# A change to a kernel

A Trainium2 kernel in raw Bass. Each change is traced through the code before it is run; then its result is given, and at the end why.

## The inputs

From the reference program:

~~~python
kernel_name = 'mk_adj_preln_d2_adj_r2_c84d4b'
_drawn_inputs = setup_inputs
def setup_inputs(seed: int=0):
    np.random.seed(seed)
    _w = jnp.asarray
    def _rec_inputs():
        import jax
        import jax.numpy as jnp
        _gk = jax.random.key(seed)
        x = -9.806e-05 + 1 * jax.random.normal(jax.random.fold_in(_gk, 1), (4096, 128), jnp.float32)
        _a = jax.random.bernoulli(jax.random.fold_in(_gk, 2), 0.00390625, (4096, 4096))
        _a = jnp.logical_or(_a, jnp.swapaxes(_a, -1, -2))
        _a = jnp.logical_or(_a, jnp.eye(4096, dtype=bool))
        _af = _a.astype(jnp.float32)
        _af = _af * jax.random.uniform(jax.random.fold_in(_gk, 3), (4096, 4096), jnp.float32, 0.05, 1)
        adj = _af
        return (x, adj)
    x, adj = _rec_inputs()
    def _L0_gnn_setup():
        import jax, jax.numpy as jnp
        import numpy as np
        def _lap_mul(A, x):
            d = 1.0 / jnp.sqrt(jnp.sum(A, axis=-1))
            return d[:, None] * (A @ (d[:, None] * x))
        key = jax.random.key(seed)
        k1, k2, k3, k4, k5, k6 = jax.random.split(key, 6)
        N, D_IN, D_OUT = (2048, 128, 128)
        x = jax.random.normal(k1, (N, D_IN), dtype=jnp.float32)
        A = jax.random.uniform(k2, (N, N), dtype=jnp.float32)
        s1 = 1.0 / np.sqrt(D_IN)
        W1 = jax.random.uniform(k3, (D_IN, D_OUT), minval=-s1, maxval=s1, dtype=jnp.float32)
        b1 = jax.random.uniform(k4, (D_OUT,), minval=-s1, maxval=s1, dtype=jnp.float32)
        W2 = jax.random.uniform(k5, (D_IN, D_OUT), minval=-s1, maxval=s1, dtype=jnp.float32)
        b2 = jax.random.uniform(k6, (D_OUT,), minval=-s1, maxval=s1, dtype=jnp.float32)
        return {'x': x, 'A': A, 'W1': W1, 'b1': b1, 'W2': W2, 'b2': b2, 'sigma': 1, 'k': 4}
    _L0_gnn_all = _L0_gnn_setup()
    _L0_gnn_in = {k: v for k, v in _L0_gnn_all.items() if k in ('W1', 'b1', 'W2', 'b2')}
    del _L0_gnn_all
    def _L1_gnn_setup():
        import jax, jax.numpy as jnp
        import numpy as np
        N = 8192
        F_IN = 128
        F_OUT = 128
        key = jax.random.key(seed)
        k1, k2, k3, k4 = jax.random.split(key, 4)
        x = jax.random.normal(k1, (N, F_IN), dtype=jnp.float32)
        adj = jax.random.uniform(k2, (N, N), dtype=jnp.float32)
        bound = 1.0 / np.sqrt(2 * F_IN)
        W = jax.random.uniform(k3, (F_OUT, 2 * F_IN), minval=-bound, maxval=bound, dtype=jnp.float32)
        b = jax.random.uniform(k4, (F_OUT,), minval=-bound, maxval=bound, dtype=jnp.float32)
        return {'x': x, 'adj': adj, 'W': W, 'b': b}
    _L1_gnn_all = _L1_gnn_setup()
    _L1_gnn_in = {k: v for k, v in _L1_gnn_all.items() if k in ('W', 'b')}
    del _L1_gnn_all
    return {'x': x, 'adj': adj, 'L0_gnn_W1': _L0_gnn_in['W1'], 'L0_gnn_b1': _L0_gnn_in['b1'], 'L0_gnn_W2': _L0_gnn_in['W2'], 'L0_gnn_b2': _L0_gnn_in['b2'], 'L1_gnn_W': _L1_gnn_in['W'], 'L1_gnn_b': _L1_gnn_in['b']}
def setup_inputs(seed=0):
    import zlib
    import numpy as np
    out = dict(_drawn_inputs(seed))
    spreads = {}
    factors = {'L0_gnn_W1': 5.883, 'L0_gnn_b1': 8.0, 'L1_gnn_b': 5.22}
    for name, (base, spread) in spreads.items():
        noise = np.random.default_rng([zlib.crc32(name.encode()), seed]).standard_normal(out[name].shape)
        drawn = base * np.exp(spread * noise) if base else spread * noise
        out[name] = jnp.asarray(drawn.astype(out[name].dtype))
    for name, factor in factors.items():
        out[name] = (out[name] * factor).astype(out[name].dtype)
    return out
~~~

## The kernel

This version passes the check below. Parts that the changes do not touch are left out, as marked.

~~~python
from contextlib import ExitStack
import concourse.bass as bass
from concourse import mybir
F32 = mybir.dt.float32
F32R = mybir.dt.float32r
U32 = mybir.dt.uint32
ACT = mybir.ActivationFunctionType
ALU = mybir.AluOpType
AX_X = mybir.AxisListType.X
N = 4096
F = 128
P = 128
QD = 4
R = 32
TILES = N // P
U = 4
GROUPS = TILES // U
GI = U * P
UNIT_COLS = U * R
CHUNK_UNITS = 2
CHUNK_COLS = CHUNK_UNITS * UNIT_COLS
CHUNKS = GROUPS // CHUNK_UNITS
SLOTS = 4
TSLOTS = 4
TOPK = 4
SPREAD = 4
LN_EPS = 1e-5
DMA = 16
def gnn_kernel(nc, x, adj, W1, b1, W2, b2, W, b, out):
    x_v = x.rearrange("(a q u h s) f -> q a h s u f", a=CHUNKS, q=QD, u=U, h=2)
    out_v = out.rearrange("(a q u h s) f -> q h s a u f", a=CHUNKS, q=QD, u=U, h=2)
    adj_v = adj.rearrange("(a m h r) (c q k) -> q r a h m c k", a=CHUNKS, m=QD * U, h=2, c=CHUNKS, q=QD)
# ... lines 33 to 39 left out
    at = nc.dram_tensor("transposed", (GROUPS, GROUPS, P, U * GI), F32).ap()
    ctx = ExitStack()
    with ctx:
# ... lines 43 to 46 left out
        def rounded(name, of, shape, dt=F32R):
            return nc.alloc_sbuf_tensor_at(name, shape, dt, offset=places[of])
        def sem(name):
            return ctx.enter_context(nc.semaphore(name))
        araw = sb("araw", [P, SLOTS, U * QD, CHUNK_COLS])
        tr = sb("tr", [P, TSLOTS, U, GI])
        xs = sb("xs", [P, TILES, F])
        hs = sb("hs", [P, TILES, F])
        ys = sb("ys", [P, TILES, F])
        zt_hi = sb("zt_hi", [P, QD, TILES, R], F32R)
        zt_lo = sb("zt_lo", [P, QD, TILES, R], F32R)
        sq_rows = sb("sq_rows", [P, QD, TILES, R], F32R)
        araw_r = rounded("araw_r", "araw", [P, GROUPS, U, GI])
# ... lines 60 to 66 stand in the diff
        zs_hi = sb("zs_hi", [P, 2, P], F32R)
        zs_lo = sb("zs_lo", [P, 2, P], F32R)
        w1s = sb("w1s", [F, F])
        w2s = sb("w2s", [F, F])
        ws_t = sb("ws_t", [F, F])
        wn_t = sb("wn_t", [F, F])
        bias = sb("bias", [P, F])
# ... lines 74 to 77 left out
        part = sb("part", [P, 2, CHUNKS, U * QD])
        deg = sb("deg", [P, TILES])
        dinv = sb("dinv", [P, TILES])
# ... lines 81 to 97 left out
        hs_g = hs[:].rearrange("p (u g) f -> p g u f", g=GROUPS)
        ys_g = ys[:].rearrange("p (u g) f -> p g u f", g=GROUPS)
        deg_g = deg[:].rearrange("p (u g) -> p g u", g=GROUPS)
        dinv_g = dinv[:].rearrange("p (u g) -> p g u", g=GROUPS)
        idx_even = idx[:].rearrange("p (i two) k -> p i two k", two=2)[:, :, 0]
        idx_g = idx[:].rearrange("p (u g) k -> p g u k", g=GROUPS)
        zt_hi_g = zt_hi[:].rearrange("p q (u g) s -> p g u q s", g=GROUPS)
        zt_lo_g = zt_lo[:].rearrange("p q (u g) s -> p g u q s", g=GROUPS)
        sq_rows_g = sq_rows[:].rearrange("p q (u g) s -> p g u q s", g=GROUPS)
        out_t_m = out_t[:].rearrange("p (u Q r) -> p Q u r", u=U, Q=QD)
        def by_block(flat):
            return flat.rearrange("p (Q u r) -> p Q u r", Q=QD, u=U)
        xs_m = [xs_g[:, g].rearrange("p u (Q r) -> p Q u r", r=R) for g in range(GROUPS)]
        stats = out_t[:, 2 * F:2 * F + TILES * 6].rearrange("p (t k) -> p t k", k=6)
        w_raw = out_t[:, 0:2 * F]
        keys = [araw[:, 2 + i].rearrange("p c k -> p (c k)") for i in range(2)]
        hw_sb = tr[:, 2:4].rearrange("p a b (c f) -> p (a b c) f", f=F)
        blocks, place, key_place, beyond, step = [
            z_st[:, i // 2].rearrange("p (h t k) -> p h t k", h=2, k=TOPK)[:, i % 2] for i in range(5)]
        step = step[:, :, 0:TOPK - 1]
        cand = t_st[:]
        cand_f = t_st[:].rearrange("p k f -> p (k f)")
        def wide(b):
            return b.rearrange("p q t s -> p (q t s)")
        gath = wide(zt_lo[:].bitcast(F32)).rearrange("p (i u k f) -> p i u k f", i=2, u=U, k=TOPK)
        y_hi, y_lo = [wide(b[:]).rearrange("p (t f) -> p t f", f=F) for b in (zt_hi, sq_rows)]
        h_hi, h_lo = ys_r[:], hs_r[:]
# ... lines 125 to 131 stand in the diff
        ps_z = ps[:, 2]
        ps_t = ps[:, 3]
        ps_q = ps[:, 4]
        ps_d = ps[:, 5]
        junk = [ps[:, 6], ps[:, 7]]
        x_in = sem("x_in")
        w_in = sem("w_in")
        bias_in = sem("bias_in")
        consts = sem("consts")
        const_st = sem("const_st")
        a_in = [sem(f"a_in{i}") for i in range(GROUPS)]
        at_out = [sem(f"at_out{i}") for i in range(UT)]
        u_used = sem("u_used")
# ... lines 145 to 152 stand in the diff
        deg_mm = sem("deg_mm")
        deg_done = sem("deg_done")
        sqrt_done = sem("sqrt_done")
        y_ready = sem("y_ready")
        var_ready = sem("var_ready")
        ln_ready = sem("ln_ready")
# ... lines 159 to 172 left out
        zl_done = sem("zl_done")
# ... lines 174 to 177 left out
        zs_ready = sem("zs_ready")
# ... lines 179 to 215 left out
        sd_done = sem("sd_done")
        h2_done = sem("h2_done")
        kept = sem("kept")
        xb_ready = sem("xb_ready")
        chained = sem("chained")
        junk_written = sem("junk_written")
# ... lines 222 to 255 stand in the diff
        CAND = TOPK * DMA
        GATHER = U * TOPK * DMA
        STORE = QD * DMA
        CONSTS = 1 + QD
        def act_sums(g, c):
            return c != CHUNKS - 1 and (c != 1 or g >= 5)
        consumed = []
        n_dve = n_act = 0
        for n, (g, c) in enumerate(part_a):
            n_act += act_sums(g, c)
            n_dve += not act_sums(g, c)
# ... lines 267 to 273 stand in the diff
            STAGE_A.append(max(ends[k] + 4, STAGE_A[-1] + 9))
        STAGE_B = [t + 4 for t in STAGE_A]
        STAGE_C = [t + 7 for t in STAGE_A]
        ADD = [t + LAG for t in ends]
# ... lines 278 to 286 stand in the diff
                eng.wait_ge(x_in, X_IN)
            eng.wait_ge(signal, value)
        def load_first(gp):
# ... lines 290 to 296 stand in the diff
                    for first in range(SPREAD):
                        for q in quarter_pair:
                            gp.dma_start(araw[R * q + first:R * q + R:SPREAD, c],
                                         adj_v[q, first:R:SPREAD, g // 2, g % 2, :, c]).then_inc(a_first_in[c], DMA)
        def flat(x3):
            return x3.rearrange("p u f -> p (u f)")
        @block.sync
        def _(sp):
            for q in range(QD):
                for g in range(GROUPS):
                    sp.dma_start(xs_g[R * q:R * q + R, g], x_v[q, g // 2, g % 2]).then_inc(x_in, DMA)
            sp.dma_start(w_raw, W).then_inc(w_in, DMA)
            sp.dma_start(w2s[:], W2).then_inc(w_in, DMA)
# ... lines 310 to 331 stand in the diff
                    g = sp.snap(g2 % GROUPS)
                    src = at[bass.ds(g, 1), j].rearrange("o p k -> (o p) k")
                else:
                    if g2 > 0:
                        sp.wait_ge(u_used, g2 * GROUPS + ((j if place is None else place) + 1 - GROUPS))
                    src = at[g2 % GROUPS, j]
# ... lines 338 to 345 stand in the diff
            for q in range(QD):
                for g in range(GROUPS):
                    sp.dma_start(xs_g[R * q:R * q + R, g], x_v[q, g // 2, g % 2]).then_inc(x_again, DMA)
            sp.wait_ge(z_done, GROUPS)
            sp.dma_start(bias[:], b2.partition_broadcast(P)).then_inc(bias_in, DMA)
            def keys_store(pair):
                for c in range(4):
                    if c == 0 and not (isinstance(pair, int) and pair == 0):
                        sp.wait_ge(cand_in, pair * CAND)
                    wait_alone(sp, key_ev, pair * 8 + (c + 1))
                    sp.dma_start(keys_lane[:, c * 1024:c * 1024 + 1024], keys[0][:, c * 1024:c * 1024 + 1024]).then_inc(keys_out, DMA)
            keys_store(0)
            sp.wait_ge(t_used, USED1)
            for p in range(2):
# ... lines 360 to 365 stand in the diff
                    load_unit(0, n * CHUNK_UNITS + half)
            with sp.Fori(1 + SLOTS // 2, TILES // 2) as pair:
                keys_store(pair)
            sp.wait_ge(x_b2, TILES // 2 - 1)
            sp.wait_ge(kept, 1)
            sp.dma_start(bias[:], b.partition_broadcast(P)).then_inc(bias_in, DMA)
# ... lines 372 to 379 left out
            for q in range(QD):
                sp.dma_start(table_v[q], hs[R * q:R * q + R]).then_inc(table_out, DMA)
            with sp.Fori(1, GROUPS) as g2:
                for j in range(GROUPS):
                    load_unit(g2, j)
            for j in range(GROUPS):
                load_unit(GROUPS, j)
            with sp.Fori(GROUPS + 1, 2 * GROUPS) as g2:
                for j in range(GROUPS):
                    load_unit(g2, j)
# ... lines 390 to 392 left out
        def _(gp):
# ... lines 394 to 396 left out
            fold_v = fold[:].rearrange("p (a b) -> p a b", b=R)
            for q in range(QD):
                gp.affine_select(out=fold_v, in_=fold_v, compare_op=ALU.not_equal, fill=1.0, base=-R * q,
                                 pattern=[[0, QD], [-1, R]], channel_multiplier=1).then_inc(consts, 1)
                gp.wait_ge(consts, 2 + q)
            def stage_tile(it, par):
                if not (isinstance(it, int) and it < 2):
                    gp.wait_ge(bank_mm, (it - 1) * 4)
                dst_h = zs_hi[:, par].rearrange("p (q s) -> p q s", s=R)
                dst_l = zs_lo[:, par].rearrange("p (q s) -> p q s", s=R)
                gp.tensor_copy(dst_h, zt_hi[:, :, bass.ds(it, 1), :].rearrange("p q o s -> p q (o s)")).then_inc(zs_ready, 1)
                gp.tensor_copy(dst_l, zt_lo[:, :, bass.ds(it, 1), :].rearrange("p q o s -> p q (o s)")).then_inc(zs_ready, 1)
# ... lines 409 to 420 left out
                        bounds_check=P * TILES - 1).then_inc(cand_in, DMA)
            def keep_top(it, par, pair):
                if par:
                    gp.wait_ge(max_done, pair + 1)
                else:
                    gp.wait_ge(cand_used, pair + 1)
# ... lines 427 to 432 stand in the diff
            def add_bias(pair):
                two = xs[:, bass.ds(pair * 2, 2), :]
                return gp.tensor_tensor(two, two, bias[:].unsqueeze(1).broadcast_to([P, 2, F]), ALU.add)
            gp.wait_ge(x_again, X_IN)
            gp.wait_ge(bias_in, 2 * DMA)
            with gp.Fori(1, TILES // 2) as pair:
# ... lines 439 to 444 left out
            add_bias(TILES // 2 - 1).then_inc(kept, 1)
# ... lines 446 to 455 left out
            decoded(gp.tensor_copy(place, idx_even))
            decoded(gp.tensor_scalar(blocks, blocks, float(F), None, ALU.mult))
            decoded(gp.tensor_tensor(step, blocks[:, :, 1:TOPK], blocks[:, :, 0:TOPK - 1], ALU.subtract))
            decoded(gp.tensor_scalar(step, step, -float(F), None, ALU.add))
            decoded(gp.tensor_tensor(key_place, place, blocks[:, :, 0:1].broadcast_to([P, TILES // 2, TOPK]), ALU.add))
            for i in range(1, TOPK):
                decoded(gp.tensor_scalar(beyond, place, float(F * i), None, ALU.is_ge))
                decoded(gp.tensor_tensor(beyond, beyond, step[:, :, i - 1:i].broadcast_to([P, TILES // 2, TOPK]), ALU.mult))
                decoded(gp.tensor_tensor(key_place, key_place, beyond, ALU.add))
            decoded(gp.tensor_copy(idx_even, key_place))
            def gather_group(g, i):
# ... lines 467 to 469 left out
                src = idx_g[:, g] if isinstance(g, int) else idx_g[:, bass.ds(g, 1)].rearrange("p o u k -> p (o u) k")
                gp.tensor_copy(idx_st[:, i].rearrange("p (u k) -> p u k", u=U), src).then_inc(idx_ready, 1)
# ... lines 472 to 478 left out
            def keep_h2(g):
# ... lines 480 to 484 left out
                gp.tensor_tensor(lo, z_st[:], hi.bitcast(F32), ALU.subtract).then_inc(kept, 1)
                x_g = xs_g[:, g] if isinstance(g, int) else xs_g[:, bass.ds(g, 1)].rearrange("p o u f -> p (o u) f")
                gp.tensor_tensor(x_g, x_g, bias[:].unsqueeze(1).broadcast_to([P, U, F]), ALU.add).then_inc(xb_ready, 1)
# ... lines 488 to 501 left out
        def _(act):
# ... lines 503 to 505 left out
            def normalize(g):
                for u in range(U):
                    t = GROUPS * u + g
                    act.activation(hs[:, t], xs[:, t], ACT.Relu, bias=negmr[:, t:t + 1], scale=tmp32[:, t:t + 1]).then_inc(h_done, 1)
# ... lines 510 to 514 left out
            def row_sums(g, c):
# ... lines 516 to 519 left out
                for m in range(QD * U):
                    if n_sums + m >= U:
                        act.wait_ge(junk_written, n_sums + m - U + 1)
                    act.activation(junk[(m // 2) % 2][:, m % 2 * CHUNK_COLS:(m % 2 + 1) * CHUNK_COLS], araw[:, c, m], ACT.Copy,
# ... lines 524 to 527 left out
            def ht_copy(g):
# ... lines 529 to 531 left out
                act.activation(flat(t_st[:]), ps_t, ACT.Copy).then_inc(ht_ev, 1)
            def hw_store(g):
                act.wait_ge(hw_mm, g + 1)
                if g >= 1:
                    act.wait_ge(z_out[(g - 1) % 2], ((g - 1) // 2 + 1) * QD * DMA)
                act.activation(flat(z_st[:]), ps_q, ACT.Copy).then_inc(hw_ev, 1)
                act.wait_ge(hw_ev, g + 1)
                for q in range(QD):
                    act.dma_start(hw_v[q, :, g], z_st[R * q:R * q + R]).then_inc(z_out[g % 2], DMA)
            def root(g):
# ... lines 542 to 548 stand in the diff
                if g >= 1:
                    keep_partial(g - 1)
                ht_copy(g)
                if act_sums(g, 1):
                    row_sums(g, 1)
                if g == 0:
                    normalize(1)
# ... lines 556 to 561 left out
            def finish_first(k):
                g = F1[k]
                act.wait_ge(zt_mm, k + 1)
                if k == 0:
                    for i in range(UT):
                        act.wait_ge(at_out[i], STORED[i])
# ... lines 568 to 570 left out
                act.activation(flat(t_st[:]), ps_t, ACT.Square).then_inc(zt_ev, 1)
# ... lines 572 to 576 left out
                act.activation(sq_rows_g[0:R, g], ps_q[0:R].rearrange("p (u q s) -> p u q s", u=U, q=QD), ACT.Copy).then_inc(qh_done, 1)
                act.wait_ge(sq_done, k + 1)
                act.activation(flat(z_st[R:2 * R]).bitcast(F32R), ps_q[R:2 * R], ACT.Copy).then_inc(qh_done, 1)
# ... lines 580 to 594 left out
            act.wait_ge(t_used, USED1)
            for par in range(2):
                leave(par, par, 0)
            with act.Fori(1, TILES // 2) as pair:
                for par in range(2):
                    leave(pair * 2 + par, par, pair)
            def split_high(g2, place, j=None):
# ... lines 602 to 608 stand in the diff
            vals_f = vals[:].rearrange("p t k -> p (t k)")
            act.wait_ge(s_arg, 1)
            act.activation(vals_f, vals_f, ACT.Sqrt).then_inc(s_root, 1)
            act.wait_ge(s_root, 1)
            act.activation(vals_f, vals_f, ACT.Exp, scale=-0.5).then_inc(s_exp, 1)
            act.wait_ge(deg2, 1)
            act.activation(tmp32[:], tmp32[:], ACT.Sqrt).then_inc(deg2_root, 1)
            for j in range(GROUPS):
                act.wait_ge(y_ready, GROUPS + j + 1)
                act.activation(by_unit(y_hi)[j], by_unit(ys[:])[j], ACT.Copy).then_inc(y_hi_done, 1)
            def evacuate(g, bank, done, base_z):
# ... lines 620 to 622 left out
                act.activation(out_t_m, by_block(acc[bank]), ACT.Copy).then_inc(acc_read, 1)
# ... lines 624 to 626 left out
            def normalize_second(g):
                act.wait_ge(kept, g + 1)
# ... lines 629 to 634 left out
            def transposed_second(g):
                act.wait_ge(zt_mm, g + (GROUPS + 1))
                act.wait_ge(q_mm, g + GROUPS)
                act.activation(flat(t_st[:]), ps_t, ACT.Copy).then_inc(zt_ev, 1)
            def group_second(g, i, first=0, prev=None, before=None):
                for j in range(first, GROUPS):
# ... lines 641 to 651 left out
            group_second(0, 0, first=2)
# ... lines 653 to 656 left out
            for place in range(GROUPS):
                split_high(GROUPS, place)
                if place == 2:
                    evacuate(GROUPS - 1, 1, 0, GROUPS)
                if place == 3:
# ... lines 662 to 665 left out
            def store(g, a, i):
                act.wait_ge(z_done, g + (2 * GROUPS + 1))
                src = (z_st, t_st)[i]
                for q in range(QD):
                    dst = out_v[q, i, :, a] if isinstance(a, int) else out_v[q, i, :, bass.ds(a, 1)].rearrange("s o u f -> s (o u) f")
                    act.dma_start(dst, src[R * q:R * q + R]).then_inc(z_out[i], DMA)
# ... lines 672 to 684 left out
            store(GROUPS - 1, CHUNKS - 1, 1)
        @block.vector
        def _(v):
            count = [0]
            def link(ins):
                count[0] += 1
                ins.then_inc(chained, 1)
                v.wait_ge(chained, count[0])
            v.memset(ident[:], 0.0).then_inc(const_st, 1)
            v.memset(fold[:], 0.0).then_inc(const_st, 1)
            v.memset(neghalf[:], -0.5).then_inc(const_st, 1)
# ... lines 696 to 702 stand in the diff
            link(ins)
            for t in range(TILES):
                ins = v.bn_aggr(out=mv[:, t], in_=stats[:, t])
            link(ins)
            v.tensor_scalar(tmp32[:], mv[:, :, 1], LN_EPS, None, ALU.add).then_inc(var_ready, 1)
# ... lines 708 to 723 stand in the diff
                v.wait_ge(h_done, (g + 1) * U)
                v.tensor_tensor(ys_g[:, g], hs_g[:, g], dinv_g[:, g].unsqueeze(2).broadcast_to([P, U, F]), ALU.mult)\
                    .then_inc(y_ready, 1)
            for n, (g, c) in enumerate(part_a):
                v.wait_ge(a_first_in[c], (g + 1) * PER_LOAD)
                if not act_sums(g, c):
# ... lines 730 to 744 stand in the diff
                        ins = v.tensor_copy(deg_g[R * q:R * q + R, g], ps_d[R * q:R * q + R, q * U:q * U + U])
                    ins.then_inc(deg_done, 1)
                    if not LATE[g]:
                        make_y(g)
            def add_partial(k_f):
                g = F1[k_f]
                v.wait_ge(t_used, TILES_A + ends[k_f])
                v.tensor_tensor(xs_m[g], by_block(acc[(GROUPS + k_f - 1) % 2]), xs_m[g], ALU.add).then_inc(acc_read, 1)
            def make_z(k_f):
# ... lines 754 to 763 left out
                for u in range(U):
                    t = GROUPS * u + g
                    ins = v.scalar_tensor_tensor(z_st[:, u], ps_z[:, u * F:u * F + F], dinv[:, t:t + 1], bias[:], ALU.mult, ALU.add)
                link(ins)
                v.scalar_tensor_tensor(z_st[:], z_st[:], 0.1, z_st[:], ALU.mult, ALU.max).then_inc(z_done, 1)
# ... lines 769 to 773 left out
            def split_sq(k_f):
                g = F1[k_f]
                v.wait_ge(qh_done, 2 * k_f + 2)
                v.tensor_tensor(sq_rows_g[R:2 * R, g], ps_q[R:2 * R].rearrange("p (u q s) -> p u q s", u=U, q=QD),
                                z_st[R:2 * R].rearrange("p u (q s) -> p u q s", s=R), ALU.subtract).then_inc(q_done, 1)
            def stages(before, after):
                for k_f in range(GROUPS):
                    if before < SPLIT_Z[k_f] <= after:
                        split_z(k_f)
                    if before < SPLIT_SQ[k_f] <= after:
                        split_sq(k_f)
                    if k_f + 1 < GROUPS and before < ADD[k_f + 1] <= after:
                        add_partial(k_f + 1)
                    if before < MAKE_Z[k_f] <= after:
                        make_z(k_f)
            for t in range(SPLIT_SQ[-1]):
                stages(t, t + 1)
            v.wait_ge(sq_done, GROUPS)
            v.tensor_scalar(nsq[:], nsq[:], -1.0, None, ALU.mult).then_inc(nsq_done, 1)
# ... lines 793 to 796 left out
            link(v.tensor_scalar(lane_rows[:], i8[:, 0, 0:1], float(TILES), None, ALU.mult))
# ... lines 798 to 836 left out
            link(v.tensor_scalar(vals_f, vals_f, -1.0, 0.0, ALU.mult, ALU.max))
            v.tensor_scalar(vals_f, vals_f, 1e-10, None, ALU.add).then_inc(s_arg, 1)
            def split_low(g2, place, j=None):
                j = place if j is None else j
                wait_alone(v, hi_done, g2 * GROUPS + (place + 1))
                v.tensor_tensor(ring_lo[:, j], ring[:, j], ring_hi[:, place % TSLOTS].bitcast(F32), ALU.subtract).then_inc(lo_done, 1)
            for j in range(2):
                split_low(0, j)
            v.wait_ge(s_exp, 1)
            link(v.tensor_reduce(tmp32[:], vals[:], axis=AX_X, op=ALU.add))
            v.tensor_tensor(tmp32[:], tmp32[:], deg[:], ALU.add).then_inc(deg2, 1)
# ... lines 848 to 854 stand in the diff
            v.tensor_tensor(hs[:], hw_sb, dinv[:].unsqueeze(2).broadcast_to([P, TILES, F]), ALU.mult).then_inc(gw_ready, 1)
            for j in range(GROUPS):
                v.wait_ge(y_hi_done, j + 1)
                v.tensor_tensor(by_unit(y_lo)[j], by_unit(ys[:])[j], by_unit(y_hi)[j].bitcast(F32), ALU.subtract).then_inc(y_lo_done, 1)
            base2 = count[0]
            PER_FINISH2 = TOPK - 1
            def finish_second_a(g, i):
                v.wait_ge(z_mm, g + (GROUPS + 1))
                v.wait_ge(gath_in[i], (g - i) * (GATHER // 2) + GATHER)
                for kk in range(TOPK):
                    for u in range(U):
                        s_k = vals[:, bass.ds(g + GROUPS * u, 1), kk:kk + 1].rearrange("p o k -> p (o k)")
                        own = out_t[:, u * F:u * F + F]
                        before = ps_z[:, u * F:u * F + F] if kk == 0 else own
                        ins = v.scalar_tensor_tensor(own, gath[:, i, u, kk], s_k, before, ALU.mult, ALU.add)
# ... lines 870 to 874 left out
                for u in range(U):
                    x_u = xs[:, bass.ds(g + GROUPS * u, 1), :].rearrange("p o f -> p (o f)")
                    ins = v.scalar_tensor_tensor(x_u, out_t[:, u * F:u * F + F], dinv[:, bass.ds(g + GROUPS * u, 1)], x_u, ALU.mult, ALU.add)
# ... lines 878 to 889 left out
            def finish_second_b(g):
# ... lines 891 to 893 left out
                v.scalar_tensor_tensor(negmr[:, 0:U], mv[:, 0:U, 0], -1.0, tmp32[:, 0:U], ALU.mult, ALU.mult).then_inc(z_done, 1)
# ... lines 895 to 899 left out
            def group_second(g, i, prev, before, first=0):
                for j in range(first, GROUPS):
# ... lines 902 to 909 left out
            def finish_third(g, i):
                v.wait_ge(z_mm, g + (2 * GROUPS + 1))
                if isinstance(g, int):
                    src = xs_g[:, g]
                    v.wait_ge(z_out[i], GROUPS // 2 * QD * DMA)
                else:
                    src = xs_g[:, bass.ds(g, 1)].rearrange("p o u f -> p (o u) f")
                    v.wait_ge(z_out[i], (g - i) * (QD * DMA // 2) + GROUPS // 2 * QD * DMA)
                v.tensor_tensor((z_st, t_st)[i][:], ps_z.rearrange("p (u f) -> p u f", u=U), src, ALU.add).then_inc(z_done, 1)
# ... lines 919 to 925 left out
            group_second(0, 0, None, None, first=2)
# ... lines 927 to 930 left out
            for place in range(GROUPS):
                split_low(GROUPS, place)
                if place == TSLOTS - 1:
# ... lines 934 to 944 left out
        def _(pe):
# ... lines 946 to 948 left out
            pe.transpose(ps_z[:, F:2 * F], w_raw[:, F:2 * F], ident[:]).then_inc(wt_mm, 1)
            def four(dst, lhs, rhs):
                for u in range(U):
                    ins = pe.matmul(dst[:, u * F:u * F + F], lhs[:, u * P:u * P + P], rhs, start=True, stop=True)
                return ins
            def transposes(dst, src):
# ... lines 955 to 972 stand in the diff
                    if g >= 1:
                        pe.wait_ge(ht_ev, g)
                    transposes(ps_t, lambda u: hs[:, GROUPS * u + g]).then_inc(ht_mm, 1)
                    if g >= 2:
                        pe.wait_ge(acc_read, g - 1)
                if c == CHUNKS - 1:
                    pe.wait_ge(ht_ev, g + 1)
                    if g >= 1:
                        pe.wait_ge(hw_ev, g)
                    four(ps_q, flat(t_st[:]), w2s[:]).then_inc(hw_mm, 1)
                    pe.wait_ge(part_dve, consumed[n][0])
                    pe.wait_ge(part_act, consumed[n][1])
                    if g >= 1:
                        pe.wait_ge(deg_done, g)
# ... lines 987 to 998 stand in the diff
            def finish_first_a(k_f):
                pe.wait_ge(acc_read, GROUPS + k_f)
                if k_f >= 1:
                    pe.wait_ge(z_done, k_f)
                for u in range(U):
                    ins = pe.matmul(ps_z[:, u * F:u * F + F], xs_g[:, F1[k_f], u], w1s[:], start=True, stop=True)
# ... lines 1005 to 1010 left out
            def finish_first_c(k_f):
# ... lines 1012 to 1014 left out
                pe.matmul(ps_q, neghalf[:], flat(t_st[:]), start=True, stop=True).then_inc(q_mm, 1)
            def stages(before, after):
                for k_f in range(GROUPS):
                    if before < STAGE_B[k_f] <= after:
                        finish_first_b(k_f)
                    if before < STAGE_C[k_f] <= after:
                        finish_first_c(k_f)
# ... lines 1022 to 1036 stand in the diff
                pe.wait_ge(zs_ready, it * 2 + 2)
                for c in range(8):
                    cols = slice(c * 512, c * 512 + 512)
                    if c % 2 == 0 and not (isinstance(it, int) and it < 1):
                        pe.wait_ge(key_ev, it * 4 + (c // 2 - 3))
                    zh = zt_hi[:].rearrange("p q t s -> p (q t s)")[:, cols]
                    zl = zt_lo[:].rearrange("p q t s -> p (q t s)")[:, cols]
                    sq = sq_rows[:].rearrange("p q t s -> p (q t s)")[:, cols]
                    pe.matmul(ps[:, c], pick[:], sq, start=True, stop=False)
                    pe.matmul(ps[:, c], zs_hi[:, par], zl, start=False, stop=False)
                    pe.matmul(ps[:, c], zs_lo[:, par], zh, start=False, stop=False)
                    ins = pe.matmul(ps[:, c], zs_hi[:, par], zh, start=False, stop=True)
# ... lines 1049 to 1054 stand in the diff
                for par in range(2):
                    distances(pair * 2 + par, par)
            def unit(g2, j, bank, hi, lo, place=None, tiles=range(U)):
                place = j if place is None else place
# ... lines 1059 to 1065 stand in the diff
                    ins = pe.matmul(acc[bank], hi[:, t], t_hi, start=False, stop=place == GROUPS - 1 and i == U - 1)
                if U - 1 in tiles:
                    ins.then_inc(u_used, 1)
            def finish_second_a(g):
                pe.wait_ge(acc_read, g + 2 * GROUPS)
                pe.wait_ge(z_done, g + GROUPS)
                four(ps_z, out_t[:], w2s[:]).then_inc(z_mm, 1)
# ... lines 1073 to 1076 left out
            def finish_second_c(g):
                pe.wait_ge(zt_ev, g + (GROUPS + 1))
                pe.wait_ge(q_done, g + GROUPS)
                four(ps_q, flat(t_st[:]), ws_t[:]).then_inc(q_mm, 1)
            def group_second(g, i, prev, before):
                pe.wait_ge(acc_read, g + (2 * GROUPS - 2))
                for j in range(GROUPS):
                    if isinstance(g, int) and g == 0:
                        pe.wait_ge(y_lo_done, j + 1)
                    unit(g, j, i, y_hi, y_lo)
# ... lines 1087 to 1092 left out
            def finish_third(g):
                pe.wait_ge(acc_read, g + 3 * GROUPS)
                pe.wait_ge(z_done, g + 2 * GROUPS)
                four(ps_z, out_t[:], wn_t[:]).then_inc(z_mm, 1)
            def group_third(g, i, prev):
                pe.wait_ge(acc_read, g + (3 * GROUPS - 2))
                for j in range(GROUPS):
                    unit(g + GROUPS, j, i, h_hi, h_lo)
                    if prev is not None and j == 0:
                        finish_third(prev)
            pe.wait_ge(key_ev, 4 * TILES)
            pe.wait_ge(wt_ev, 2)
            group_second(0, 0, None, None)
            group_second(1, 1, 0, None)
            with pe.Fori(1, GROUPS // 2) as pair:
                for i in range(2):
# ... lines 1109 to 1115 stand in the diff
                    finish_second_a(GROUPS - 1)
                if j == 2:
                    finish_second_c(GROUPS - 2)
                if j == 5:
                    finish_second_b(GROUPS - 1)
            finish_second_c(GROUPS - 1)
# ... lines 1122 to 1128 left out
def kernel(**inputs):
# ... lines 1130 to 1135 left out
    for name in _INS:
        a = _np.ascontiguousarray(inputs[name])
        arrays[f"in_{name}_dram"] = a
        args.append(nc.dram_tensor(f"in_{name}_dram", a.shape, _mybir.dt.from_np(a.dtype), kind="ExternalInput").ap())
    for i, (shape, dtype) in enumerate(_OUTS):
        args.append(nc.dram_tensor(f"out_{i}_dram", shape, _mybir.dt.from_np(_np.dtype(dtype)), kind="ExternalOutput").ap())
# ... lines 1142 to 1144 left out
~~~

## The check

Each version is built for the chip and then run in the instruction-level simulator with its race detector on. The run must end, and the outputs must be finite and agree with the reference within bounds. A version can fail by a data race, a semaphore race, a deadlock, NaN or inf, wrong values, a read of memory that it has not written, or a refusal by the build. The simulator fills memory that was never written with NaN and refuses most reads of bytes that still belong to an earlier tile.

## Change 1, to the kernel above

~~~diff
--- before.py
+++ after.py
@@ -60,7 +60,7 @@
         tr_r = rounded("tr_r", "tr", [P, TSLOTS, U, GI])
         ys_r = rounded("ys_r", "ys", [P, TILES, F])
         hs_r = rounded("hs_r", "hs", [P, TILES, F])
-        units_z = [rounded(f"unit_{z}", z, [P, 2, U, GI], F32) for z in ("zt_hi", "zt_lo")]
+        units_z = [rounded(f"unit_{z}", z, [P, 2, U, GI], F32) for z in ("zt_hi", "zt_lo", "sq_rows")]
         out_t = sb("out_t", [P, GI])
         z_st = sb("z_st", [P, U, F])
         t_st = sb("t_st", [P, U, F])
@@ -125,7 +125,7 @@
         ring = araw[:].rearrange("p a m k -> p (a m k)").rearrange("p (j u k) -> p j u k", j=GROUPS, u=U)
         ring_lo = araw_r[:]
         ring_hi = tr_r[:]
-        units_t = [tr[:, i] for i in range(TSLOTS - 1)] + [z[:, i] for z in units_z for i in range(2)]
+        units_t = [tr[:, i] for i in range(TSLOTS)] + [z[:, i] for z in units_z for i in range(2)]
         UT = len(units_t)
         ps = ctx.enter_context(nc.psum_tensor("ps", [P, 8, 512], F32))
         acc = [ps[:, 0], ps[:, 1]]
@@ -145,8 +145,7 @@
         a_first_in = [sem(f"a_first_in{i}") for i in range(SLOTS)]
         t_ready = sem("t_ready")
         t_used = sem("t_used")
-        diag_ready = sem("diag_ready")
-        diag_used = sem("diag_used")
+        sq_clear = sem("sq_clear")
         part_dve = sem("part_dve")
         part_act = sem("part_act")
         acc_read = sem("acc_read")
@@ -222,34 +221,28 @@
         block = ctx.enter_context(nc.Block())
         part_a = [(g, c) for g in range(GROUPS) for c in range(CHUNKS)]
         UNITS = GROUPS * GROUPS
-        def tile_at(c, place):
-            return place // 2 * GROUPS + 2 * c + place % 2
         def by_unit(tiles):
-            of = tiles.rearrange("p (v w a h) f -> p a v w h f", v=2, w=2, a=CHUNKS, h=2)
-            return [of[:, j // CHUNK_UNITS, j % CHUNK_UNITS] for j in range(GROUPS)]
-        def usable(g, c, half):
-            if c < g // 2:
-                return range(half * U, half * U + U)
-            return range(half * U, half * U + U, 2) if c == g // 2 and g % 2 else range(0)
-        units_a = []
-        for g, c in part_a:
-            for half in range(CHUNK_UNITS):
-                units_a.append((g, c, half, usable(g, c, half)))
-        diagonals = [g + (c >= g // 2) for g, c in part_a]
-        used_after = []
-        for *_, tiles in units_a:
-            used_after.append(len(tiles) + (used_after[-1] if used_after else 0))
-        TILES_A = used_after[-1]
+            of = tiles.rearrange("p (u g) f -> p g u f", g=GROUPS)
+            return [of[:, j] for j in range(GROUPS)]
+        units_a = [(g, j) for g in range(GROUPS) for j in range(GROUPS)]
+        LATE = [U <= g < GROUPS - 1 for g in range(GROUPS)]
+        def late_diag(g, j):
+            return g >= 0 and LATE[g] and j == 0
+        used_after = [None] * len(units_a)
+        TILES_A = 0
+        for n, (g, j) in enumerate(units_a):
+            due = [n] if j < g else []
+            if late_diag(g - 1, j):
+                due.append((g - 1) * GROUPS + g - 1)
+            if j == GROUPS - 1 and not LATE[g]:
+                due.append(g * GROUPS + g)
+            for m in due:
+                TILES_A += U
+                used_after[m] = TILES_A
         STORED = [sum(n % UT == i for n in range(len(units_a))) * DMA for i in range(UT)]
-        units_b = []
-        for g in reversed(range(GROUPS - 1)):
-            for c in range((g + 1) // 2, CHUNKS):
-                for half in range(CHUNK_UNITS):
-                    own = c == g // 2
-                    units_b.append((g, c, half, range(half * U + own, half * U + U, 1 + own)))
-        assert len(units_b) % GROUPS == 0
-        B_IN = len(units_b) // GROUPS * DMA
-        USED1 = TILES_A + sum(len(u[-1]) for u in units_b)
+        units_b = [(g, j) for g in reversed(range(GROUPS - 1)) for j in range(g + 1, GROUPS)]
+        B_IN = [sum(n % GROUPS == i for n in range(len(units_b))) * DMA for i in range(GROUPS)]
+        USED1 = TILES_A + len(units_b) * U
         F1 = [GROUPS - 1] + list(reversed(range(GROUPS - 1)))
         PER_LOAD = QD * SPREAD * DMA
         X_IN = QD * GROUPS * DMA
@@ -267,7 +260,7 @@
             consumed.append((n_dve, n_act))
         ends = [0]
         for g in F1[1:]:
-            ends.append(ends[-1] + CHUNKS * (GROUPS - 1 - g))
+            ends.append(ends[-1] + U * (GROUPS - 1 - g))
         LAG = 7
         STAGE_A = [1]
         for k in range(1, GROUPS):
@@ -278,9 +271,6 @@
         MAKE_Z = [t + LAG for t in STAGE_A]
         SPLIT_Z = [t + 2 + LAG for t in STAGE_B]
         SPLIT_SQ = [t + 2 + LAG for t in STAGE_C]
-        LATE = [U <= g < GROUPS - 1 for g in range(GROUPS)]
-        def late_diag(g, c, half):
-            return g >= 0 and LATE[g] and c == 0 and half == 0
         def wait_alone(eng, signal, value):
             if not isinstance(value, int):
                 value = eng.to_reg(value)
@@ -290,7 +280,6 @@
             for n, (g, c) in enumerate(part_a):
                 if n >= SLOTS:
                     gp.wait_ge(t_ready, CHUNK_UNITS * (n - SLOTS + 1))
-                    gp.wait_ge(diag_ready, diagonals[n - SLOTS])
                     gp.wait_ge(part_dve, consumed[n - SLOTS][0])
                     gp.wait_ge(part_act, consumed[n - SLOTS][1])
                 for quarter_pair in ((0, 2), (1, 3)):
@@ -310,22 +299,22 @@
             sp.dma_start(w1s[:], W1).then_inc(w_in, DMA)
             sp.dma_start(bias[:], b1.partition_broadcast(P)).then_inc(bias_in, DMA)
             def keep_unit(n):
-                g, c, half, _ = units_a[n]
+                g, j = units_a[n]
                 sp.wait_ge(t_ready, n + 1)
-                sp.dma_start(at[g, c * CHUNK_UNITS + half], flat(units_t[n % UT])).then_inc(at_out[n % UT], DMA)
+                sp.dma_start(at[g, j], flat(units_t[n % UT])).then_inc(at_out[n % UT], DMA)
             def load_upper(n):
-                g, c, half, tiles = units_b[n]
+                g, j = units_b[n]
                 slot = n % GROUPS
                 if n < GROUPS:
                     chunk = len(part_a) - CHUNKS + slot // CHUNK_UNITS
                     sp.wait_ge(t_ready, CHUNK_UNITS * (chunk + 1))
-                    sp.wait_ge(diag_ready, diagonals[chunk])
                     sp.wait_ge(part_dve, consumed[chunk][0])
                     sp.wait_ge(part_act, consumed[chunk][1])
                 else:
-                    sp.wait_ge(t_used, TILES_A + sum(len(u[-1]) for u in units_b[:n - GROUPS + 1]))
-                src = at[g, c * CHUNK_UNITS + half].rearrange("p (t k) -> p t k", t=U)
-                sp.dma_start(ring[:, slot, 0:len(tiles)], src[:, tiles[0] - half * U::tiles.step]).then_inc(a_in[slot], DMA)
+                    sp.wait_ge(t_used, TILES_A + U * (n - GROUPS + 1))
+                stored = g * GROUPS + j
+                sp.wait_ge(at_out[stored % UT], (stored // UT + 1) * DMA)
+                sp.dma_start(flat(ring[:, slot]), at[g, j]).then_inc(a_in[slot], DMA)
             def load_unit(g2, j, place=None):
                 if not isinstance(g2, int):
                     sp.wait_ge(u_used, g2 * GROUPS + (j + 1 - GROUPS))
@@ -338,8 +327,6 @@
                 sp.dma_start(flat(ring[:, j]), src).then_inc(a_in[j], DMA)
             for n in range(len(units_a)):
                 keep_unit(n)
-            for i in range(UT):
-                sp.wait_ge(at_out[i], STORED[i])
             for n in range(len(units_b)):
                 load_upper(n)
             sp.wait_ge(z_mm, GROUPS)
@@ -360,6 +347,8 @@
                 sp.wait_ge(z_out[p], GROUPS // 2 * QD * DMA)
             for q in range(QD):
                 sp.dma_start(hw_sb[R * q:R * q + R], hw_tv[q]).then_inc(hw_in, DMA)
+            for i in range(UT):
+                sp.wait_ge(at_out[i], STORED[i])
             for n in range(SLOTS // 2):
                 keys_store(1 + n)
                 for half in range(CHUNK_UNITS):
@@ -427,6 +416,11 @@
                 gp.tensor_copy(vals[:, bass.ds(it, 1), :].rearrange("p o k -> p (o k)"), m8[:, par, 0:TOPK]).then_inc(top_kept, 1)
                 gp.tensor_copy(idx[:, bass.ds(it, 1), :].rearrange("p o k -> p (o k)"), i8[:, par, 0:TOPK]).then_inc(top_kept, 1)
             load_first(gp)
+            for i in range(UT - 2, UT):
+                gp.wait_ge(at_out[i], STORED[i])
+                last = max(n for n in range(len(units_a)) if n % UT == i and used_after[n])
+                gp.wait_ge(t_used, used_after[last])
+            gp.memset(sq_rows[2 * R:P].bitcast(F32), 0.0).then_inc(sq_clear, 1)
             gp.wait_ge(zl_done, GROUPS)
             for par in range(2):
                 stage_tile(par, par)
@@ -542,7 +536,7 @@
                 act.wait_ge(deg_done, g + 1)
                 act.activation(root_deg[:], deg_g[:, g], ACT.Sqrt).then_inc(sqrt_done, 1)
             def keep_partial(g):
-                act.wait_ge(diag_used, g + 1)
+                act.wait_ge(t_used, used_after[g * GROUPS + g])
                 act.activation(xs_m[g], by_block(acc[g % 2]), ACT.Copy).then_inc(acc_read, 1)
             for g in range(GROUPS):
                 row_sums(g, 0)
@@ -602,7 +596,7 @@
                 j = place if j is None else j
                 if not isinstance(g2, int) or g2 * GROUPS + place >= TSLOTS:
                     act.wait_ge(u_used, g2 * GROUPS + (place - TSLOTS + 1))
-                wait_alone(act, a_in[j], g2 * DMA + (B_IN + DMA))
+                wait_alone(act, a_in[j], g2 * DMA + (B_IN[j] + DMA))
                 act.activation(ring_hi[:, place % TSLOTS], ring[:, j], ACT.Copy).then_inc(hi_done, 1)
             for j in range(2):
                 split_high(0, j)
@@ -696,7 +690,6 @@
             link(v.memset(pick[:].bitcast(F32), 0.0))
             v.memset(pick[0:1].bitcast(F32), 1.0)
             v.memset(pick[R:R + 1].bitcast(F32), 1.0)
-            v.memset(sq_rows[2 * R:P].bitcast(F32), 0.0)
             v.wait_ge(x_in, X_IN)
             for t in range(TILES):
                 ins = v.bn_stats(out=stats[:, t], in_=xs[:, t])
@@ -708,16 +701,14 @@
             v.wait_ge(sqrt_done, 1)
             link(v.reciprocal(tmp32[:], tmp32[:]))
             v.scalar_tensor_tensor(negmr[:], mv[:, :, 0], -1.0, tmp32[:], ALU.mult, ALU.mult).then_inc(ln_ready, 1)
-            def transposed(out, slot, off, tiles):
-                src = araw[:, slot, :, off:off + tiles * R].rearrange("p m (t s) -> p t m s", s=R)
-                return v.transpose(out.rearrange("p t (m s) -> p t m s", s=R), src)
             def unit(n):
-                g, c, half, _ = units_a[n]
+                g, j = units_a[n]
                 if n >= UT:
                     v.wait_ge(at_out[n % UT], n // UT * DMA)
                     if used_after[n - UT]:
                         v.wait_ge(t_used, used_after[n - UT])
-                transposed(units_t[n % UT], c, half * UNIT_COLS, U).then_inc(t_ready, 1)
+                src = araw[:, j // CHUNK_UNITS].rearrange("p m (t h s) -> p h t m s", h=CHUNK_UNITS, s=R)[:, j % CHUNK_UNITS]
+                v.transpose(units_t[n % UT].rearrange("p t (m s) -> p t m s", s=R), src).then_inc(t_ready, 1)
             def make_y(g):
                 v.wait_ge(sqrt_done, g + 2)
                 link(v.reciprocal(dinv_g[:, g], root_deg[:]))
@@ -730,15 +721,10 @@
                     if g >= 2:
                         v.wait_ge(deg_mm, g - 1)
                     v.tensor_reduce(part[:, g % 2, c], araw[:, c], axis=AX_X, op=ALU.add).then_inc(part_dve, 1)
-                for half in range(CHUNK_UNITS):
-                    unit(n * CHUNK_UNITS + half)
-                    if late_diag(g - 1, c, half):
+                for j in range(c * CHUNK_UNITS, c * CHUNK_UNITS + CHUNK_UNITS):
+                    unit(g * GROUPS + j)
+                    if late_diag(g - 1, j):
                         make_y(g - 1)
-                if c == g // 2:
-                    if g >= 1:
-                        v.wait_ge(diag_used, g)
-                    own = araw[:, c].rearrange("p m (t h s) -> p h t m s", h=2, s=R)[:, g % 2]
-                    v.transpose(tr[:, TSLOTS - 1].rearrange("p t (m s) -> p t m s", s=R), own).then_inc(diag_ready, 1)
                 if c == CHUNKS - 1:
                     v.wait_ge(deg_mm, g + 1)
                     for q in range(QD):
@@ -848,7 +834,7 @@
             v.wait_ge(deg2_root, 1)
             link(v.reciprocal(dinv[:], tmp32[:]))
             for j in range(GROUPS):
-                v.tensor_tensor(by_unit(ys[:])[j], by_unit(hs[:])[j], by_unit(dinv[:].unsqueeze(2))[j].broadcast_to([P, 2, 2, F]), ALU.mult)\
+                v.tensor_tensor(by_unit(ys[:])[j], by_unit(hs[:])[j], by_unit(dinv[:].unsqueeze(2))[j].broadcast_to([P, U, F]), ALU.mult)\
                     .then_inc(y_ready, 1)
             v.wait_ge(y_ready, 2 * GROUPS)
             v.wait_ge(hw_in, QD * DMA)
@@ -955,18 +941,15 @@
                 for u in range(U):
                     ins = pe.transpose(dst[:, u * F:u * F + F], src(u), ident[:])
                 return ins
-            def first_unit(ready, n, rhs, c, tiles, bank, start, stop):
+            def first_unit(ready, n, rhs, j, bank, start, stop):
                 pe.wait_ge(ready, n)
-                for i, place in enumerate(tiles):
-                    pe.matmul(acc[bank], ys[:, tile_at(c, place)], rhs(i, place),
-                              start=start and i == 0, stop=stop and i == len(tiles) - 1).then_inc(t_used, 1)
+                for i in range(U):
+                    pe.matmul(acc[bank], ys[:, i * GROUPS + j], rhs[:, i], start=start and i == 0, stop=stop and i == U - 1)\
+                        .then_inc(t_used, 1)
             def diagonal(g):
-                pe.wait_ge(diag_ready, g + 1)
                 pe.wait_ge(y_ready, g + 1)
-                for cc in range(CHUNKS):
-                    ins = pe.matmul(acc[g % 2], ys[:, cc * GROUPS + g], tr[:, TSLOTS - 1, cc],
-                                    start=g == 0 and cc == 0, stop=cc == CHUNKS - 1)
-                ins.then_inc(diag_used, 1)
+                n_u = g * GROUPS + g
+                first_unit(t_ready, n_u + 1, units_t[n_u % UT], g, g % 2, g == 0, True)
             for n, (g, c) in enumerate(part_a):
                 if c == 0:
                     pe.wait_ge(h_done, (g + 1) * U)
@@ -987,12 +970,11 @@
                     for cc in range(CHUNKS):
                         ins = pe.matmul(ps_d[:, 0:U * QD], fold[:], part[:, g % 2, cc], start=cc == 0, stop=cc == CHUNKS - 1)
                     ins.then_inc(deg_mm, 1)
-                for half in range(CHUNK_UNITS):
-                    n_u = n * CHUNK_UNITS + half
-                    tiles = units_a[n_u][-1]
-                    if tiles:
-                        first_unit(t_ready, n_u + 1, lambda i, place: units_t[n_u % UT][:, place % U], c, tiles, g % 2, c == 0 and half == 0, False)
-                    if late_diag(g - 1, c, half):
+                for j in range(c * CHUNK_UNITS, c * CHUNK_UNITS + CHUNK_UNITS):
+                    n_u = g * GROUPS + j
+                    if j < g:
+                        first_unit(t_ready, n_u + 1, units_t[n_u % UT], j, g % 2, j == 0, False)
+                    if late_diag(g - 1, j):
                         diagonal(g - 1)
                 if c == CHUNKS - 1 and not LATE[g]:
                     diagonal(g)
@@ -1022,15 +1004,13 @@
                     if before < STAGE_A[k_f] <= after:
                         finish_first_a(k_f)
             k = 0
-            for n, (g, c, half, tiles) in enumerate(units_b):
-                j = GROUPS - 2 - g
-                first = n == 0 or units_b[n - 1][0] != g
-                if first:
-                    pe.wait_ge(acc_read, GROUPS + j - 1)
-                first_unit(a_in[n % GROUPS], (n // GROUPS + 1) * DMA, lambda i, place: ring[:, n % GROUPS, i], c, tiles, (GROUPS + j) % 2,
-                           first, c == CHUNKS - 1 and half == CHUNK_UNITS - 1)
-                stages(k, k + len(tiles))
-                k += len(tiles)
+            for n, (g, j) in enumerate(units_b):
+                bank = (2 * GROUPS - 2 - g) % 2
+                if j == g + 1:
+                    pe.wait_ge(acc_read, 2 * GROUPS - 3 - g)
+                first_unit(a_in[n % GROUPS], (n // GROUPS + 1) * DMA, ring[:, n % GROUPS], j, bank, j == g + 1, j == GROUPS - 1)
+                stages(k, k + U)
+                k += U
             for t in range(USED1 - TILES_A, STAGE_C[-1]):
                 stages(t, t + 1)
             def distances(it, par):
@@ -1049,6 +1029,7 @@
                     if c % 2:
                         ins.then_inc(bank_mm, 1)
             pe.wait_ge(q_done, GROUPS)
+            pe.wait_ge(sq_clear, 1)
             for par in range(2):
                 distances(par, par)
             with pe.Fori(1, TILES // 2) as pair:
@@ -1059,7 +1040,7 @@
                 if 0 in tiles:
                     pe.wait_ge(lo_done, g2 * GROUPS + (place + 1))
                 for i in tiles:
-                    t = tile_at(j // CHUNK_UNITS, j % CHUNK_UNITS * U + i)
+                    t = i * GROUPS + j
                     t_hi, t_lo = ring_hi[:, place % TSLOTS, i], ring_lo[:, j, i]
                     pe.matmul(acc[bank], hi[:, t], t_lo, start=place == 0 and i == 0, stop=False)
                     pe.matmul(acc[bank], lo[:, t], t_hi, start=False, stop=False)
@@ -1109,7 +1090,7 @@
                     group_second(pair * 2 + i, i, pair * 2 + (i - 1), pair * 2 + (i - 2))
             pe.wait_ge(acc_read, 3 * GROUPS - 2)
             for j in range(GROUPS):
-                pe.wait_ge(kept, j // CHUNK_UNITS * 2 + 3)
+                pe.wait_ge(kept, j + 2)
                 unit(GROUPS, j, 0, h_hi, h_lo)
                 if j == 0:
                     finish_second_b(GROUPS - 2)
~~~

### Trace

1. Hunks in order.
- `units_z` gains an F32 alias of `sq_rows`; `units_t` uses all 4 `tr` slots plus 6 alias slots, so UT goes from 7 to 10.
- `diag_ready`/`diag_used` removed, `sq_clear` added.
- `by_unit`, `units_a` (64 pairs (g, j)), `used_after`, `units_b` (28 pairs), `B_IN` per slot, `USED1`.
- `ends` uses U for CHUNKS, both 4; `LATE` moved up.
- `load_first` drops the `diag_ready` wait.
- `keep_unit` stores `at[g, j]`; `load_upper` waits `at_out` per unit, loads the whole ring slot.
- The full `at_out` wait on SP moves behind the `hw_sb` load.
- GpSimd waits slots 8, 9, then memsets `sq_rows[64:128]`, increments `sq_clear`.
- `keep_partial` waits `t_used`; `split_high` waits `B_IN[j]`.
- Vector: memset removed, new transpose source, diagonal transpose removed, broadcast shape `[P, U, F]`.
- PE: `first_unit`, `diagonal`, `units_b` loop, `sq_clear` wait, tile index `i * GROUPS + j`, `kept` wait `j + 2`.

2. Is the index mapping right? A chunk c has 256 columns `(t h s)`, t = 0..3. The removed diagonal took `[:, g % 2]` of chunk `g // 2` and paired block cc with `ys[:, cc * GROUPS + g]`. The new `unit` takes chunk `j // 2`, `h = j % 2`, pairs block i with `ys[:, i * GROUPS + j]`. Cross-check with the old `tile_at`: place = 2t + h gives t·8 + 2c + h = t·8 + j. The mapping is identical, and `by_unit(...)[j]` holds tiles u·8 + j, the same set.

3. Counts. LATE holds for g = 4, 5, 6. Off-diagonal units with j < g: 28; diagonals: 8; TILES_A = 36·4 = 144. Order in `used_after`: unit first, then the late diagonal at j = 0, then the own diagonal after j = 7. PE issues `first_unit`, `diagonal(g - 1)`, then `diagonal(g)` after chunk 3: same order. Values: diag0 = 4, (1,0) = 8, diag1 = 12, diag2 = 24, diag3 = 40, (4,0..3) = 44..56, (5,0) = 60, diag4 = 64, (5,4) = 80, (6,0) = 84, diag5 = 88, (6,5) = 108, (7,0) = 112, diag6 = 116, (7,6) = 140, diag7 = 144. `ends[7]` = 4·28 = 112 = USED1 − TILES_A. These agree.

4. Is a slot overwritten before the diagonal reads it, or does the wait deadlock? `unit(n)` waits `t_used >= used_after[n - 10]`. Diagonal g is unit 9g, rewritten at 9g + 10 = (g+1, g+2). For g = 0: unit (1,2) waits `t_used >= 4`; diag0 needs `y_ready >= 1`, made at the end of group 0. For g = 4: unit 36 is rewritten at 46 = (5,6), waits 64; diag4 needs `make_y(4)`, issued after unit (5,0). For g = 6: 64 is past the last unit. Other slots: unit 50 = (6,2) waits `used_after[40]` = 60, met in group 5. Entries that stay None (j > g) skip the wait and keep the `at_out` wait. No cycle forms here.

5. The removed `diag_ready` waits guarded `araw` against the extra transpose. That transpose is gone; the remaining readers are covered by `t_ready >= 2(n - 3)` and `part_dve`/`part_act`. `keep_partial(g)` waits the value of diagonal g's last matmul; the Trainium skill, "TensorE: Matmul & The Clock Gate", states matmuls complete in program order, so the bank is finished.

6. Do the new `at_out` waits land on ambiguous values? Each `at_out[i]` has one store in flight, since `unit(n)` waits `n // UT * DMA` before rewriting. All `keep_unit` are issued before any `load_upper`. n = 0 is (6,7): stored 55, slot 5, waits 96 = STORED[5]. n = 1 is (5,6): stored 46, waits 80 on slot 6, whose final value is 96. n = 27 is (0,7): stored 7, waits 16. Store k+1 of a slot is issued after `t_ready`, which follows Vector's wait for store k's full count, so 80 can only be met by store 46 complete. The DRAM read of `at[g, j]` is ordered by that line.

7. Ring overwrite in `load_upper`. Ring slot s is half of `araw[:, s // 2]`; chunk = 28 + s // 2, waits `t_ready >= 2(chunk + 1)`: 58 for slots 0, 1; 64 for slots 6, 7. For n = 8: `t_used >= 148`, the end of unit 0; n = 27: 224, end of unit 19, slot 3. `B_IN` = 64 for slots 0–3, 48 for 4–7; `split_high` waits one load more. `load_unit(0, 0..3)` comes after `sp.wait_ge(t_used, USED1)`.

8. PSUM flags in `units_b`: bank (14 − g) % 2 equals the old (8 + j) % 2 with j = 6 − g; the wait 13 − g equals 8 + j − 1. Start at j = g + 1, stop at j = 7. `add_partial(1)` reads bank 0 for g = 6 after `t_used >= 148`. Consistent.

9. Aliases reused after the moved SP wait. Last units: 60–63 in `tr` slots 0–3, 54–57 in the `zt` aliases, 58, 59 in `sq_rows`.
- `hw_sb` = `tr[:, 2:4]` is now loaded before SP's full `at_out` wait. SP first waits `z_done >= 8` and `z_out[p]`; `finish_first(0)` on ACT waits all `at_out[i] >= STORED[i]` over the new UT. `make_z` for later k depends on ACT's chain in lines left out, but `keys_store(0)` waits `key_ev`, from `leave`, which ACT runs after `finish_first`; that `leave` increments `key_ev` is in lines left out. PE reads end by `USED1`.
- ACT writes `sq_rows_g[0:R]` in `finish_first`, after its `at_out` waits and `zt_mm`, which PE raises after the part A matmuls. Vector's `split_sq` waits `qh_done`, so it inherits both.
- `split_z`, the writer of `zt_lo`, is left out. Before the change it was also behind SP's wait through `a_in`. Stores 54–57 precede it in fact, but what it waits for is in lines left out.

10. GpSimd memset. Slot 8: units with a value include 58 = (7,2), 124; slot 9: 59 = (7,3), 128. STORED[8] = STORED[9] = 96. The waits cover the last PE and DMA readers, and through them the transposes. Partitions 64–127 are disjoint from ACT's 0–31 and Vector's 32–63. The operand is SBUF, F32, starting at partition 64, legal for GpSimd. PE waits `sq_clear` before `distances`. Rows 0–63 are fully rewritten per g, so no adjacency data remains under `pick`.

11. `pe.wait_ge(kept, j + 2)`: `kept` is 1 from `add_bias`, then one printed increment per `keep_h2`. The old wait 2c + 3 covered groups 2c, 2c + 1, so value g + 2 means group g. Unit j reads only group j. The old values fit this count exactly (9 at j = 7).

12. Weighing. Mapping, counts and slot waits close on printed lines. The riskiest accesses are the GpSimd memset over the new alias, closed by `gp.wait_ge(at_out[i], STORED[i])` and the `t_used` wait, and `load_upper`, closed by its per-unit `at_out` wait. The open point is `split_z` against stores 54–57, a possible data race not shown by printed lines. The forecast is a pass.

Verdict before the run: it passes the check (chance of passing: 70 in 100).

### Result

The version failed with a data race.

~~~text
RaceCondition: Serialization hazard (Pool instruction with Q7 core 0 writing SBUF partitions 64-79 then Pool instruction with Q7 core 4 writing SBUF partitions 64-79): the earlier instruction is Pool instruction #523 and engine Pool is only synchronized with Pool instructions through #10 when the current instruction issues; two Q7 cores both reading, or both writing, the same 16 SBUF partitions at the same time can corrupt data and hang the Pool engine (seen on trn2 hardware). Make the Pool engine wait for the earlier instruction's completion before it issues the current one.
Earlier instruction:
I-1236 :  PL Memset wait:S[t_used]>=128 out=[dt.float32@sq_rows_set+262144:[[4096, 64], [1, 4096]]] mode=Const constant=0  update:S[sq_clear]++1
Current instruction:
I-1238 :  PL TensorCopy wait:S[zl_done]>=8 out=[dt.float32r@zs_hi_set:[[256, 128], [1, 128]]] in=[dt.float32r@zt_hi_set:[[4096, 128], [1024, 4], [1, 32]]]  update:S[zs_ready]++1
~~~

## Trying a fix

The message names two Pool instructions. The earlier, I-1236, is the new `gp.memset(sq_rows[2 * R:P]...)`: Q7 cores are counted from the operand's start partition, 64, so its core 0 writes partitions 64-79. The current one, I-1238, is the first `gp.tensor_copy(dst_h, ...)` of `stage_tile(0, 0)`: it starts at partition 0, so core 4 writes 64-79. Only `gp.wait_ge(zl_done, GROUPS)` stands between them, and that counts no memset completion; `sq_clear` is waited on by PE alone. Disjoint tensors do not help, because the hazard goes by partitions. The memset's move from Vector to GpSimd set this off. The repair must make Pool wait for `sq_clear` before `stage_tile`. Directly behind the memset, it covers both copies. The other printed Pool compute instructions start at partition 0.

~~~diff
--- before.py
+++ after.py
@@ -422,4 +422,5 @@
                 gp.wait_ge(t_used, used_after[last])
             gp.memset(sq_rows[2 * R:P].bitcast(F32), 0.0).then_inc(sq_clear, 1)
+            gp.wait_ge(sq_clear, 1)
             gp.wait_ge(zl_done, GROUPS)
             for par in range(2):
~~~

The memset raises `sq_clear` to 1 on completion, so Pool issues no `stage_tile` copy while a core still writes partitions 64-79. The count is incremented once and never lowered; PE's `pe.wait_ge(sq_clear, 1)` is unaffected, and no cycle arises, since the memset's own waits do not depend on `stage_tile`. The remaining risk is a later fault hidden by this stop, in the moved `at_out` wait or the new tile order. Both trace consistently, so a pass is likely. Chance of passing: 87 in 100.

The patched version passed the check.

The run confirms that ordering the memset before the copies removes the reported hazard and that no further fault follows in the check; the patched version was not run on a chip. The patch cures the fault, since Pool now waits for the completion itself. It gives up only Pool's freedom to go on while the memset runs, and nothing of the change. The wait could equally stand after `gp.wait_ge(zl_done, GROUPS)`, directly before the first `stage_tile`.

## Why change 1 failed

The deciding rule comes from the message: two Q7 cores must not both read, or both write, the same 16 SBUF partitions at once, whichever tensors they touch. Before the change `stage_tile` stood as it does now, but this memset ran on Vector, and each `affine_select` on `fold_v` was followed by `gp.wait_ge(consts, 2 + q)`.

The message reports corruption and hangs seen on trn2. The Trainium skill, "GPSIMD Engine Reference", agrees that consecutive Pool instructions are no barrier between cores.

The trace in hindsight. Step 10 stopped short at these sentences, which are true as far as they go: "Partitions 64–127 are disjoint from ACT's 0–31 and Vector's 32–63. The operand is SBUF, F32, starting at partition 64, legal for GpSimd." It checked the memset against earlier users of the bytes and against PE, but never against the next GpSimd instruction. The printed code showed what was needed for that check. The warning in "GPSIMD Engine Reference" about unsynchronised cores was reason to make it, though it names only a read of another core's output. Step 12 then called the memset closed, which is false, and so is the forecast of a pass that rests on it.

The counts hold on recount: TILES_A 144, USED1 256, and 128 for slot 9's `t_used` wait. The trace's one open suspicion, `split_z` against stores 54–57, stands unchanged in the patched version, and the check reported nothing there.

To carry over. When an instruction is moved onto GpSimd, compare the start partitions of its operands with those of the GpSimd instructions before and after it. Where the starts differ so that two different Q7 cores both read, or both write, the same 16 partitions, even of different tensors, GpSimd must be known to have waited for the earlier instruction's completion before it issues the later one. A core's read of what a different core wrote needs such a wait as well.
